# A change to a kernel

A Trainium2 kernel in raw Bass. Each change is traced through the code before it is run; then its result is given, and at the end why.

## The inputs

The reference program's inputs, by name, type and shape:

~~~text
L0_attn_X: float32 [4, 512, 512]
L0_attn_ln_w: float32 [512]
L0_attn_ln_b: float32 [512]
L0_attn_W_in: float32 [512, 1536]
L0_attn_W_out: float32 [512, 512]
L0_ffn_gate_w: float32 [512, 64]
L0_ffn_bias: float32 [64]
L0_ffn_w_gate: float32 [64, 512, 192]
L0_ffn_w_up: float32 [64, 512, 192]
L0_ffn_w_down: float32 [64, 192, 512]
L0_ffn_ws_gate: float32 [512, 192]
L0_ffn_ws_up: float32 [512, 192]
L0_ffn_ws_down: float32 [192, 512]
~~~

## The kernel

This version passes the check below. Parts that the changes do not touch are left out, as marked.

~~~python
from contextlib import ExitStack
import concourse.bass as bass
import numpy as np
from concourse import mybir
F32 = mybir.dt.float32
F32R = mybir.dt.float32r
U32 = mybir.dt.uint32
ALU = mybir.AluOpType
ACT = mybir.ActivationFunctionType
AX = mybir.AxisListType.X
D = 512
T = 2048
NT = 16
B = 4
S = 512
NH = 16
DH = 32
E = 64
# ... lines 19 to 24 left out
ROW = D + E
EPS = 1e-5
BIG = 3.0e38
# ... lines 28 to 33 stand in the diff
NP = 8
C_ID, C_TK, C_N = 0, 128, 272
def shape_constants():
# ... lines 37 to 42 left out
    ang = np.repeat((np.arange(S, dtype=np.float32)[:, None] * inv[None, :]).astype(np.float32), 2, axis=-1)
    r = np.zeros((DH, 2, S), np.float32)
# ... lines 45 to 55 left out
def macaron_kernel(nc, X_in, ln_w, ln_b, W_in, W_out, gate_w, bias, w_gate, w_up, w_down,
# ... lines 57 to 59 left out
    with ExitStack() as ctx:
        base = 16 * 1024 + 128
        names = {}
        def at(name, off, shape, dt=F32):
            names[name] = names.get(name, 0) + 1
            return nc.alloc_sbuf_tensor_at(f"{name}_{names[name]}", shape, dt, offset=base + off)
        def sem(name):
            return ctx.enter_context(nc.semaphore(name))
        X = at("X", 0, [128, NT, D])
# ... lines 69 to 73 left out
        ps = [ctx.enter_context(nc.psum_tensor(f"ps{i}", [128, 2, 512], F32)) for i in range(4)]
        def bank(i):
            return ps[i // 2][:, i % 2, :]
        s_x = [sem(f"s_x{g}") for g in range(4)]
        s_c, s_ln, s_fw, s_gw = sem("s_c"), sem("s_ln"), sem("s_fw"), sem("s_gw")
        s_wqk, s_wv, s_rp, s_wo = sem("s_wqk"), sem("s_wv"), sem("s_rp"), sem("s_wo")
        ya_d, yb_d, yc_d = [nc.dram_tensor(n, [T, D], F32, kind="Internal").ap() for n in ("ya_d", "yb_d", "yc_d")]
        AW = 156 * KB
        wqk = at("wqk", AW, [128, 2, 4, 2, 128], F32R)
        wv = [at("wv", AW + 16 * KB, [128, 4, D], F32R), at("wv", 131 * KB, [128, 4, D], F32R)]
        wout = at("wout", AW + 24 * KB, [128, 4, D])
        rp = at("rp", AW + 32 * KB, [128, 2, S])
        AT = 35 * KB
        St = [at("St", AT + 16 * KB * j, [98, 2, 4, S], F32R) for j in range(3)]
        xT = [at("xT", AT + 48 * KB + 8 * KB * j, [128, 4, S], F32R) for j in range(2)]
        V = [at("V", AT + 64 * KB + 8 * KB * j, [128, 4, D]) for j in range(2)]
# ... lines 90 to 95 stand in the diff
        t2 = at("t2", o + 4 * KB, [128, 2, S])
        ZH = [at("ZH", o + 8 * KB + 2 * KB * j, [128, D]) for j in range(2)]
# ... lines 98 to 105 left out
        OP, NM = [at("sm", o + 608 + 64 * j, [128, NT]) for j in range(2)]
        VEa, SQa, TMa = [at("sm", AW + 48 * KB + 128 * j, [128, 2, NT]) for j in range(3)]
# ... lines 108 to 114 stand in the diff
        s_m = [sem(f"s_m{j}") for j in range(3)]
        a_ones, a_add, a_fill = sem("a_ones"), sem("a_add"), sem("a_fill")
        a_bs, a_mv, a_ve, a_ln, a_sq, a_rs, a_stat = [sem("a_" + x) for x in ("bs", "mv", "ve", "ln", "sq", "rs", "stat")]
        a_zh, a_xz, a_tt, a_xF, a_xh, a_xT = [sem("a_" + x) for x in ("zh", "xz", "tt", "xF", "xh", "xT")]
        a_Vmm, a_V, a_P, a_shuf, a_rot, a_cos, a_qk = [sem("a_" + x) for x in ("Vmm", "V", "P", "shuf", "rot", "cos", "qk")]
# ... lines 120 to 127 stand in the diff
        s_dn = [sem(f"s_dn{r}") for r in range(NR)]
        s_xn = [sem(f"s_xn{r}") for r in range(8)]
# ... lines 130 to 134 left out
        f_bs, f_mv, f_ve, f_ln, f_sq, f_rs, f_xn, f_tr, f_xT, f_lg = [sem("f_" + x) for x in (
            "bs", "mv", "ve", "ln", "sq", "rs", "xn", "tr", "xT", "lg")]
# ... lines 137 to 139 left out
        f_bT, f_bTs, f_gt, f_gu, f_sg, f_h, f_d, f_ev = [sem("f_" + x) for x in ("bT", "bTs", "gt", "gu", "sg", "h", "d", "ev")]
        class Ffn:
            def __init__(f, n, y, ring_at, gw_at, ws_at, A1, A2):
                f.n, f.y = n, y
                f.ring = [(at("gu", g * KB, [128, 4, 4, F]), at("wd", d * KB, [128, 3, D])) for g, d in ring_at]
                f.gw = at("gw", gw_at * KB, [128, 4, E])
                f.wsgu = at("wsgu", ws_at * KB, [128, 2, 4, F])
                f.wsd = at("wsd", (ws_at + 6) * KB, [128, 2, D])
                A1, A2 = A1 * KB, A2 * KB
                f.xnT = at("xnT", A1, [128, 4, T])
                f.XN = at("XN", A1 + 32 * KB, [128, 4, D])
# ... lines 151 to 191 left out
        f1 = Ffn(0, (ya_d, yb_d), [(g, g + 12) for g in (46, 64, 82, 100, 0, 166)] + [(18, 184), (190, 158)], 35, 36, 118, 158)
        f2 = Ffn(1, (o_rows, yc_d), [(36, 48), (107, 119), (125, 137), (143, 18), (0, 12), (165, 177), (183, 24), (54, 157)], 66, 56, 67, 157)
        def stored(e, f, i):
            n = len(f.xn)
            e.wait_ge(s_xn[i % n], 32 * f.n + 16 * (i // n + 1))
        def scattered(e, f, x):
            e.wait_ge(s_out[x % 2], 16 * (E // 2 * f.n + x // 2 + 1))
        has = {}
        turned = []
        def turn(e, who, empty, value):
            has[who] = (len(turned) + 1) % 2
            if len(turned) >= 2:
                e.wait_ge(*turned[-2])
            turned.append((empty, value))
            return bank(has[who])
        def pe_tile(e, f, i):
            e.wait_ge(f_xn, 16 * f.n + i + 1)
            if f.n == 0 and i == 0:
                e.wait_ge(s_c, 32)
            bk = turn(e, (f.n, "xT", i), f_xT, 16 * f.n + i + 1)
# ... lines 212 to 223 left out
        def pe_shared_up(e, f, gq, parts=(0, 1, 2)):
# ... lines 225 to 235 left out
            if 1 in parts:
                for c in range(4):
                    for w, o in ((gate, 0), (up, 64)):
                        t = e.matmul(bank(br)[o:o + 64, :], w[:, c, 128:F], x[:, c, :], start=(c == 0), stop=(c == 3),
                                     tile_position=(0, o), skip_group_check=True)
# ... lines 241 to 244 left out
        def pe_shared_down(e, f, gq, pairs=(0, 1)):
            h = f.hTs[gq % 2]
            for r in pairs:
# ... lines 248 to 257 left out
                e.matmul(bank(0), h[0:64, 1, a], f.wsd[0:64, 1, :], start=False, stop=True, tile_position=(0, 0),
                         skip_group_check=True).then_inc(f_dn, 1)
                e.matmul(bank(1), h[64:128, 1, b], f.wsd[64:128, 1, :], start=True, stop=False, tile_position=(64, 0),
                         skip_group_check=True)
                e.matmul(bank(1), h[:, 0, b], f.wsd[:, 0, :], start=False, stop=True, skip_group_check=True).then_inc(f_dn, 1)
# ... lines 263 to 269 left out
        def pe_first(e, f):
            e.wait_ge(f_fst, f.n + 1)
            e.transpose(bank(4)[0:CAP, 0:E], f.first[:, :], cst[0:E, C_ID:C_ID + E]).then_inc(f_fT, 1)
# ... lines 273 to 295 left out
        def pe_gate_up(e, f, q):
# ... lines 297 to 303 left out
            for m in range(2):
                bk = ps[1 + q % 2 * 2][:, m, :]
                for j in range(3):
                    for c in range(4):
                        for k in range(2):
                            t = e.matmul(bk[64 * k:64 * k + 64, CAP * j:CAP * j + CAP], gu[:, 2 * k + m, c, j:F:3],
                                         f.bufT[(2 * q + k) % 4][:, c, :], start=(c == 0), stop=(c == 3),
                                         tile_position=(0, 64 * k), skip_group_check=True)
                t.then_inc(f_gu, 1)
        def pe_down(e, f, q):
# ... lines 314 to 320 left out
            for j in range(3):
                for k in range(2):
                    p = slice(64 * k, 64 * k + 64)
                    t = e.matmul(bank(4 + k)[0:CAP, :], f.h[q % 2][p, CAP * j:CAP * j + CAP], wd[p, j, :], start=(j == 0),
                                 stop=(j == 2), tile_position=(64 * k, 0), skip_group_check=True)
                    if j == 2:
                        t.then_inc(f_d, 1)
# ... lines 328 to 337 left out
        def pe_atile(e, i):
            e.wait_ge(a_zh, i + 1)
            bk = turn(e, ("xF", i), a_xF, i + 1)
            for c in range(4):
                t = e.transpose(bk[:, 128 * c:128 * c + 128], ZH[i % 2][:, c:D:4], ident)
            t.then_inc(a_tt, 1)
        def pe_value(e, i, third):
            j = i % 4
# ... lines 346 to 352 stand in the diff
                c, (x, y) = n // 3, parts[n % 3]
                t = e.matmul(bk, xT[y][:, c, 128 * j:128 * j + 128], wv[x][:, c, :], start=(n == 0), stop=(n == 11))
            if third == 2:
                t.then_inc(a_Vmm, 1)
        def pe_project(e, u, k, third):
            b = u // 4
# ... lines 359 to 379 stand in the diff
            e.wait_ge(a_lse, u + 1)
            bk = turn(e, ("mh", u), a_mhl, u + 1)
            for qt in range(4):
                t = e.transpose(bk[0:4, 128 * qt:128 * qt + 128], Ls[:, qt, :], ident)
            t.then_inc(a_rows, 1)
        def pe_expo(e, u, j):
            d, hl, kt = St[u % 3], j % 4, j // 4
            n = 16 * u + j
            if j == 0:
                for h in range(4):
# ... lines 390 to 395 stand in the diff
                     start=True, stop=True).then_inc(a_ST, 1)
        def pe_weigh(e, u, kt):
# ... lines 398 to 401 left out
            for hl in range(4):
                n = 16 * u + 4 * kt + hl
                h = 4 * (u % 4) + hl
                e.wait_ge(a_exp, n + 1)
                t = e.matmul(bank(6)[32 * hl:32 * hl + 32, :], V[b % 2][:, kt, DH * h:DH * h + DH], PT[n % NP][:, :],
                             start=(kt == 0), stop=(kt == 3), tile_position=(0, 32 * hl), skip_group_check=True)
            t.then_inc(a_pv, 1)
        def pe_result(e, i, cs=range(4)):
            b, j = i // 4, i % 4
            if 0 in cs:
                if j == 0:
                    e.wait_ge(s_wo, 16)
                turn(e, ("x2", i), a_x2, i + 1)
            bk = bank(has["x2", i])
            for c in cs:
                if j == 0:
                    e.wait_ge(a_dr, 4 * b + c + 1)
                t = e.matmul(bk, cT[(4 * b + c) % 5][:, 128 * j:128 * j + 128], wout[:, c, :], start=(c == 0), stop=(c == 3))
            if 3 in cs:
                t.then_inc(a_O, 1)
# ... lines 422 to 435 stand in the diff
        def scores_at(j):
            return [s for s in range(16) if (j == 0 or s * 13 > 16 * (j - 1)) and s * 13 <= 16 * j]
        filled = []
        def pe_fill(e):
            filled.append(1)
            bk = turn(e, ("fill", len(filled)), a_fill, len(filled))
            e.matmul(bk[:, 0:C_N], ident, cst[:, :], start=True, stop=True).then_inc(a_fill, 1)
        def pe_busy(e, n):
            for _ in range(n):
                e.matmul(bank(2)[:, 0:C_N], ident, cst[:, :], start=True, stop=True)
        def pe_attention(e):
            pe_busy(e, 25)
# ... lines 448 to 454 stand in the diff
                    pe_logits(e, f2, 11)
                for j in range(16):
                    if u == NU - 1 and 2 <= j < 14:
                        pe_tile(e, f2, j - 2)
                    if u == NU - 1 and 6 <= j:
                        for i in {14: (8, 9), 15: (10,)}.get(j, (j - 6,)):
                            pe_logits(e, f2, i)
                    if nxt:
                        for s in scores_at(j):
                            pe_scores(e, u + 1, s)
                    if now and j >= 3:
                        pe_expo(e, u, j - 3)
                    if back and j < 3:
# ... lines 468 to 485 stand in the diff
                        e.wait_ge(a_exp, 16 * NU)
                        pe_shared_up(e, f2, 0, (0,))
                    if j in T_AT[:len(new)]:
                        pe_atile(e, new[T_AT.index(j)])
                    for h, at_ in ((0, FIRST), (1, SECOND)):
                        if j in at_:
                            third = at_.index(j)
                            if val is not None:
                                pe_value(e, val + h, third)
                            if result_of(u, h) is not None:
                                pe_result(e, result_of(u, h), ((0, 1), (2,), (3,))[third])
# ... lines 497 to 502 left out
                    if nxt and j == 15:
                        pe_rows(e, u + 1)
                    if u == NU and j in (8, 10, 12, 14):
                        pe_result(e, u - 4 + (j - 8) // 2)
        def pe_warm(e, n):
            for _ in range(n):
                e.matmul(bank(7), X[:, 0, 0:128], X[:, 0, :], start=True, stop=True)
# ... lines 510 to 547 left out
        def act_tile(e, f, i):
            e.wait_ge(f_tr, 16 * f.n + i + 1)
            if f.n and i == 0:
                e.wait_ge(a_ST, 16 * (NU - 1))
                e.wait_ge(a_Vmm, NT)
                e.wait_ge(a_P, 2 * NU)
            e.copy(f.xnT[:, :, 128 * i:128 * i + 128],
                   bank(has[f.n, "xT", i]).rearrange("p (c t) -> p c t", c=4)).then_inc(f_xT, 1)
# ... lines 556 to 560 left out
        def act_shared_down(e, f, gq, js=range(4)):
            for j in js:
                i = 4 * gq + j
                e.wait_ge(f_dn, 16 * f.n + i + 1)
                if i < 4:
                    stored(e, f, NT - len(f.xn) + i)
                else:
                    e.wait_ge(s_ys[i % 4], 64 * f.n + 16 * (i // 4))
                e.activation(f.XN[:, i % 4, :], bank(i % 2), ACT.Copy, scale=0.5).then_inc(f_shc, 1)
# ... lines 570 to 578 stand in the diff
            SC, W = f.R[0][:, :, :], f.R[5][:, :, :]
# ... lines 580 to 589 left out
            e.dma_start(f.xn_d[:, D:ROW].rearrange("(i p) e -> p i e", p=128), W).then_inc(s_w, 16)
# ... lines 591 to 593 left out
        def act_experts(e, f):
            for st in range(E // 2 + 1):
                if st < E // 2:
                    for x in (2 * st, 2 * st + 1):
                        e.wait_ge(f_bT, 64 * f.n + x + 1)
                        if st >= 2:
                            e.wait_ge(f_gu, 64 * f.n + 2 * (st - 2) + 2)
                        e.copy(f.bufT[x % 4][:, :, :], bank(x % 2)[:, 0:4 * CAP].rearrange("p (c t) -> p c t", c=4)).then_inc(f_bTs, 1)
                        if x >= 8:
                            e.wait_ge(f_ev, 64 * f.n + x - 7)
                        e.copy(f.gt[:, x % 8:x % 8 + 1], f.buf[x % NB][:, D + x:D + x + 1]).then_inc(f_gt, 1)
                q = st - 1
                if q >= 0:
                    e.wait_ge(f_gu, 64 * f.n + 2 * q + 1)
# ... lines 608 to 619 left out
        def act_atile(e, i):
# ... lines 621 to 623 left out
            if i >= 4:
                e.wait_ge(a_xT, i - 3)
            for c in range(4):
                t = e.activation(xF[i % 4][:, c, :], bank(has["xF", i])[:, 128 * c:128 * c + 128], ACT.Identity,
                                 bias=lnb[:, c:c + 1], scale=lnw[:, c:c + 1])
            t.then_inc(a_xF, 1)
        def act_split(e, u, k):
            e.wait_ge(a_qk, 2 * u + k + 1)
            if k == 0 and u:
                for h in range(4):
                    e.wait_ge(s_st[(u - 1) % 3][h], 48 * ((u - 1) // 3 + 1))
            e.copy(hi(k), lo(k)).then_inc(a_hi, 1)
        def act_scores(e, u, j):
            hl, qt = j // 4, j % 4
            n = 16 * u + j
            bk = bank((4, 5, 7)[n % 3])
            e.wait_ge(a_max, n + 1)
            e.activation(bk, bk, ACT.Exp, bias=Mx[:, qt, hl:hl + 1], accum_out=Dn[:, qt, hl:hl + 1]).then_inc(a_den, 1)
        def act_log(e, u):
            e.wait_ge(a_den, 16 * u + 16)
            if u:
                e.wait_ge(a_lse, u)
            e.activation(Ln[:, :, :], Dn[:, :, :], ACT.Ln).then_inc(a_log, 1)
        def act_expo(e, u, j):
            n = 16 * u + j
# ... lines 649 to 654 stand in the diff
            if u >= 3:
                e.wait_ge(a_ST, 16 * (u - 2))
            for j in range(2):
                e.dma_start(St[u % 3][96 + j:97 + j, 0, :, :].bitcast(F32), mh[:, j, :].bitcast(F32)).then_inc(s_m[u % 3], 16)
        def stack(e, u, hs=range(4)):
            e.wait_ge(a_lo, 2 * u + 2)
            if u >= 3:
                e.wait_ge(a_ST, 16 * (u - 2))
            for j in hs:
                for s_, x in enumerate((slice(1, 3), slice(1, 4, 2), slice(0, 3, 2))):
                    e.dma_start(St[u % 3][32 * s_:32 * s_ + 32, :, j, :].bitcast(F32),
                                HL[32 * j:32 * j + 32, x, :].bitcast(F32)).then_inc(s_st[u % 3][j], 16)
        def act_attention(e):
            e.preload_act_table(ACT.Sqrt)
            act_stats(e, 0)
# ... lines 670 to 676 stand in the diff
                    if u == NU - 2 and j == 9:
                        act_root(e, f2, 0)
                    if u == NU - 1 and 2 <= j < 14:
# ... lines 680 to 684 left out
                    if nxt:
                        for s in scores_at(j):
                            act_scores(e, u + 1, s)
                    if far and j in S_AT:
# ... lines 689 to 702 stand in the diff
            e.dma_start(lnw[:, :], ln_w.rearrange("(p c) -> p c", c=4)).then_inc(s_ln, 16)
            e.dma_start(lnb[:, :], ln_b.rearrange("(p c) -> p c", c=4)).then_inc(s_ln, 16)
# ... lines 705 to 720 stand in the diff
            for r in range(2):
# ... lines 722 to 760 left out
        def dve_tile(e, f, i):
            e.wait_ge(f_rs, f.rooted(i))
            n = len(f.xn)
            if i >= n:
                e.wait_ge(f_xT, 16 * f.n + i - n + 1)
                stored(e, f, i - n)
            e.tensor_scalar(f.xn[i % n].rearrange("p (c q) -> p c q", c=4), X[:, i, :].rearrange("p (q c) -> p c q", c=4),
                            f.MV[:, i, 0:1], f.RS[:, i:i + 1], ALU.subtract, ALU.mult).then_inc(f_xn, 1)
        def pairs(ap, r):
            return ap.rearrange("p (a b t) -> p a b t", a=2, b=2)[:, :, r, :]
        def dve_shared_mul(e, f, gq):
# ... lines 772 to 777 left out
            e.tensor_tensor(f.hTs[gq % 2][:, 0, :], f.sgs[:, 0, :], bank(bu), ALU.mult)
            for r in range(2):
                t = e.tensor_tensor(pairs(f.hTs[gq % 2][64 * r:64 * r + 64, 1, :], r), pairs(f.sgs[0:64, 1, :], r),
# ... lines 781 to 789 stand in the diff
            e.tensor_copy(wqk[:, 0, :, :, :], qkr[:, :, :, :]).then_inc(w_hi, 1)
        def dve_route(e, f):
# ... lines 792 to 799 left out
            def part(ap, o, m, j):
# ... lines 801 to 808 stand in the diff
            h1, l1 = part(P1, 0, 128, 4), part(P1, 512, 128, 4)
# ... lines 810 to 817 left out
            e.tensor_tensor(u2, l1[:, :, 0::2], l1[:, :, 1::2], ALU.max).then_inc(f_step, 1)
# ... lines 819 to 824 stand in the diff
            e.wait_ge(f_step, 15 * f.n + 5)
# ... lines 826 to 887 left out
            e.tensor_scalar(f.tokf[:, :], bank(4)[0:CAP, 0:E], float(T), float(T), ALU.is_gt, ALU.mult).then_inc(f_tokd, 1)
            e.wait_ge(f_tokd, 2 * f.n + 1)
            e.scalar_tensor_tensor(out=f.tok[:, :], in0=f.tokf[:, :], scalar=float(T), in1=bank(4)[0:CAP, 0:E],
                                   op0=ALU.add, op1=ALU.subtract).then_inc(f_tokd, 1)
        def dve_experts(e, f):
            for q in range(E // 2 + 1):
                if q < E // 2:
                    if q >= 2:
                        e.wait_ge(f_d, 64 * f.n + 2 * (q - 2) + 2)
# ... lines 897 to 902 stand in the diff
                        e.wait_ge(f_gt, 64 * f.n + x + 1)
                        if x >= NO:
                            scattered(e, f, x - NO)
                        elif x == 4:
                            for r in range(4):
                                e.wait_ge(s_ys[r], 64 * f.n + 64)
                        e.tensor_scalar(f.osb[x % NO][:, :], bank(4 + x % 2)[0:CAP, :], f.gt[:, x % 8:x % 8 + 1],
                                        None, ALU.mult).then_inc(f_ev, 1)
        def dve_stat(e, i):
            if i < 4:
                e.wait_ge(s_y0[i], 32)
                e.tensor_tensor(X[:, i, :], X[:, i, :], Y1[:, i, :], ALU.add).then_inc(a_add, 1)
            else:
                e.wait_ge(a_mv, i - 3)
            e.wait_ge(a_add, i + 1)
            e.bn_stats(BSa[:, i % 4, :], X[:, i, :]).then_inc(a_bs, 1)
            e.wait_ge(a_bs, i + 1)
            e.bn_aggr(MVa[:, i, :], BSa[:, i % 4, :]).then_inc(a_mv, 1)
        def dve_spreads(e, k):
            g = slice(4 * k, 4 * k + 4)
# ... lines 923 to 932 left out
        def dve_center(e, i):
# ... lines 934 to 936 left out
            e.tensor_scalar(ZH[i % 2][:, :], X[:, i, :], MVa[:, i, 0:1], RSa[:, 1, i:i + 1], ALU.subtract, ALU.mult).then_inc(a_zh, 1)
        def dve_halve(e, i):
            b, cols = i // 4, slice(128 * (i % 4), 128 * (i % 4) + 128)
            if b and i % 4 == 0:
                e.wait_ge(a_P, 8 * b)
                e.wait_ge(a_Vmm, 4 * b)
            e.wait_ge(a_xF, i + 1)
            e.tensor_copy(xT[0][:, :, cols], xF[i % 4][:, :, :]).then_inc(a_xh, 1)
            e.wait_ge(a_xh, i + 1)
            e.tensor_tensor(xT[1][:, :, cols], xF[i % 4][:, :, :], xT[0][:, :, cols].bitcast(F32), ALU.subtract).then_inc(a_xT, 1)
        def dve_value(e, i):
            b, j = i // 4, i % 4
            e.wait_ge(a_Vmm, i + 1)
            if b >= 2 and j == 0:
                e.wait_ge(a_pv, 4 * (4 * b - 5) + 4)
            e.tensor_copy(V[b % 2][:, j, :], bank(has["V", i])).then_inc(a_V, 1)
        def dve_project(e, u, k):
            bk = bank(has["P", u, k])
            e.wait_ge(a_P, 2 * u + k + 1)
            if u:
                e.wait_ge(a_qk, 2 * (u - 1) + k + 1)
            e.stream_shuffle(t2[:, k, :], bk, [i ^ 1 for i in range(32)]).then_inc(a_shuf, 1)
            if u == 0 and k == 0:
                e.wait_ge(s_rp, 16)
# ... lines 961 to 966 stand in the diff
            e.tensor_tensor(t2[:, k, :], t2[:, k, :], rp[:, 1, :], ALU.mult).then_inc(a_rot, 1)
            e.wait_ge(a_rot, 2 * u + k + 1)
            e.wait_ge(a_cos, 2 * u + k + 1)
            e.tensor_tensor(lo(k), lo(k), t2[:, k, :], ALU.add).then_inc(a_qk, 1)
        def rest(e, u, k):
            e.wait_ge(a_hi, 2 * u + k + 1)
            e.tensor_tensor(HL[:, 3 * k, :], lo(k), hi(k).bitcast(F32), ALU.subtract).then_inc(a_lo, 1)
        def dve_scores(e, u, j):
            hl, qt = j // 4, j % 4
            n = 16 * u + j
            e.wait_ge(a_sc, n + 1)
            if j == 0 and u:
                e.wait_ge(a_lse, u)
                e.wait_ge(a_den, 16 * u)
            e.tensor_reduce(Mx[:, qt, hl:hl + 1], bank((4, 5, 7)[n % 3]), AX, ALU.max, negate=True).then_inc(a_max, 1)
        def dve_lse(e, u):
            e.wait_ge(a_log, u + 1)
            if u:
                e.wait_ge(a_rows, u)
            e.tensor_tensor(Ls[:, :, :], Mx[:, :, :], Ln[:, :, :], ALU.subtract).then_inc(a_lse, 1)
        def dve_drain(e, u):
# ... lines 988 to 990 left out
            e.tensor_copy(cT[u % 5][:, :], bank(6)).then_inc(a_dr, 1)
        def dve_rows(e, u):
# ... lines 993 to 995 left out
            e.tensor_copy(mh[:, 0, :], bank(has["mh", u])[0:4, :]).then_inc(a_mhh, 1)
            e.wait_ge(a_mhh, u + 1)
            e.tensor_tensor(mh[:, 1, :], bank(has["mh", u])[0:4, :], mh[:, 0, :].bitcast(F32), ALU.subtract).then_inc(a_mhl, 1)
        def dve_result(e, i):
# ... lines 1000 to 1002 left out
            e.tensor_tensor(X[:, i, :], X[:, i, :], bank(has["x2", i]), ALU.add).then_inc(a_x2, 1)
        def dve_attention(e):
            for i in range(4):
                dve_stat(e, i)
# ... lines 1007 to 1010 left out
            dve_halve(e, 0)
# ... lines 1012 to 1018 stand in the diff
                    if u == NU - 2 and j == 8:
                        dve_spread(e, f2, 0)
                    if u == NU - 2 and j == 11:
                        dve_root(e, f2, 0, False)
                    if u == NU - 2 and j > 11:
# ... lines 1024 to 1029 stand in the diff
                        for s in scores_at(j):
                            dve_scores(e, u + 1, s)
                    if nxt and j == 15:
                        dve_lse(e, u + 1)
                    if back and j == 7:
# ... lines 1035 to 1058 stand in the diff
                    if val is not None and j in (10, 14):
                        dve_value(e, val + (10, 14).index(j))
                    if j in (10, 14) and result_of(u, (10, 14).index(j)) is not None:
                        dve_result(e, result_of(u, (10, 14).index(j)))
                    if j + 1 in T_AT[:len(new)]:
                        dve_center(e, new[T_AT.index(j + 1)])
                    if new_halves(u) is not None and j in H_AT:
                        dve_halve(e, new_halves(u) + H_AT.index(j))
                    if j == 11 and u + 3 < NU:
                        dve_weights(e, u + 3)
                    if u == NU and j in (8, 10, 12, 14):
                        dve_result(e, u - 4 + (j - 8) // 2)
                        dve_moments(e, f2, u - 4 + (j - 8) // 2)
                    if u == NU and j == 12:
# ... lines 1073 to 1075 left out
        def dve(e):
# ... lines 1077 to 1079 left out
            for g in range(4):
# ... lines 1081 to 1085 left out
                    dve_spread(e, f1, k)
                if g < 3:
# ... lines 1088 to 1096 stand in the diff
            dve_route(e, f2)
            dve_experts(e, f2)
        def gather(e, f, x):
# ... lines 1100 to 1102 left out
            elif x == 0:
# ... lines 1104 to 1106 left out
                for i in range(NT - len(f.xn), NT):
                    stored(e, f, i)
# ... lines 1109 to 1144 left out
        def pool_add(e, i):
            if i % 4 == 0:
                e.wait_ge(s_yx[i // 4], 32)
            e.tensor_tensor(X[:, i, :], X[:, i, :], Y1[:, i, :], ALU.add).then_inc(a_add, 1)
        def pool_weights(e, u):
# ... lines 1150 to 1180 stand in the diff
                    if j - 14 in range(len(new)):
                        pool_residual(e, new[j - 14])
# ... lines 1183 to 1196 left out
        def load(e, f, q):
            load_up(e, f, q)
            load_down(e, f, q)
        def load_up(e, f, q):
            gu = f.ring[q % NR][0]
            x = slice(2 * q, 2 * q + 2)
            for c in (slice(0, 2), slice(2, 4)):
# ... lines 1204 to 1220 left out
        def store_xn(e, f, i):
            e.wait_ge(f_xn, 16 * f.n + i + 1)
            e.dma_start(f.xn_d[128 * i:128 * i + 128, 0:D], f.xn[i % len(f.xn)]).then_inc(s_xn[i % len(f.xn)], 16)
        def sp_experts(e, f):
            e.wait_ge(f_kT, f.n + 1)
            e.wait_ge(s_w, 16 * f.n + 16)
            load(e, f, NR - 3)
            e.wait_ge(f_tokd, 2 * f.n + 2)
            e.wait_ge(f_hs, 4 * f.n + 4)
            if f.n:
                load_up(e, f, NR - 2)
# ... lines 1232 to 1237 stand in the diff
                    load_up(e, f, q)
                if q > NR:
                    e.wait_ge(f_d, 64 * f.n + 2 * (q - 1 - NR) + 2)
                    load_down(e, f, q - 1)
        def fetch(e, u):
# ... lines 1243 to 1253 stand in the diff
                e.dma_start(x[:, 4 * g:4 * g + 4, :], y[512 * g:512 * g + 512, :].rearrange("(i p) d -> p i d", p=128)).then_inc(s_yx[g], 16)
        def sp_attention(e):
            for i in range(4):
                for y, x in ((ya_d, X), (yb_d, Y1)):
                    e.dma_start(x[:, i, :], y[128 * i:128 * i + 128, :]).then_inc(s_y0[i], 16)
# ... lines 1259 to 1265 stand in the diff
                            store_xn(e, f2, i)
                    if u == NU - 1 and 5 <= j < 14:
                        store_xn(e, f2, j - 2)
                    if j == 6 and u + 3 < NU:
# ... lines 1270 to 1279 stand in the diff
                        e.wait_ge(a_ST, 16 * (NU - 1))
# ... lines 1281 to 1287 left out
        def sp(e):
            for g in range(4):
                e.dma_start(X[:, 4 * g:4 * g + 4, :],
                            x_rows[512 * g:512 * g + 512, :].rearrange("(i p) d -> p i d", p=128)).then_inc(s_x[g], 16)
                if g == 0:
# ... lines 1293 to 1306 stand in the diff
            sp_experts(e, f1)
# ... lines 1308 to 1311 left out
            for i in range(12, NT):
                store_xn(e, f2, i)
            e.wait_ge(a_O, NT)
            for q in range(3):
                load(e, f2, q)
            e.wait_ge(s_y, 128)
            for q in (3, 4):
                load(e, f2, q)
# ... lines 1320 to 1342 left out
~~~

## The check

Each version is built for the chip and then run in the instruction-level simulator with its race detector on. The run must end, and the outputs must be finite and agree with the reference within bounds. A version can fail by a data race, a semaphore race, a deadlock, NaN or inf, wrong values, a read of memory that it has not written, or a refusal by the build. The simulator fills memory that was never written with NaN and refuses most reads of bytes that still belong to an earlier tile.

## Change 1, to the kernel above

~~~diff
--- before.py
+++ after.py
@@ -28,6 +28,7 @@
 KB = 1024
 NR, NB, NO = 8, 6, 8
 NU = 4 * B
+NDIR = 4
 R_MASK, R_V8, R_REP, R_KEY = 12, 13, 14, 15
 R_SEL, R_SELW, R_WTS = 1, 2, 3
 MARK = 2.0e38
@@ -90,6 +91,7 @@
         PT = [at("PT", AT + 80 * KB + 2 * KB * j, [128, S]) for j in range(NP)]
         Y1 = at("Y1", AT + 16 * KB, [128, NT, D])
         HL = at("HL", AT + 104 * KB, [128, 4, S], F32R)
+        HX = at("HX", AT + 104 * KB, [128, 4, S])
         o = AW + 36 * KB
         cT = [at("cT", AT + 112 * KB + 2 * KB * j, [128, S]) for j in range(4)] + [at("cT", o + 12 * KB, [128, S])]
         mh = at("mh", o, [4, 2, S], F32R)
@@ -108,7 +110,7 @@
         def hi(k):
             return HL[:, 1 + k, :]
         def lo(k):
-            return HL[:, 3 * k, :].bitcast(F32)
+            return HX[:, 3 * k, :]
         s_y0 = [sem(f"s_y0{i}") for i in range(4)]
         s_yx = [sem(f"s_yx{g}") for g in range(4)]
         s_st = [[sem(f"s_st{j}_{h}") for h in range(4)] for j in range(3)]
@@ -120,8 +122,9 @@
         a_hi, a_lo, a_sc, a_max, a_den, a_log, a_lse = [sem("a_" + x) for x in ("hi", "lo", "sc", "max", "den", "log", "lse")]
         a_rows, a_mhh, a_mhl = [sem("a_" + x) for x in ("rows", "mhh", "mhl")]
         a_ST, a_exp, a_pv, a_dr, a_O, a_x2 = [sem("a_" + x) for x in ("ST", "exp", "pv", "dr", "O", "x2")]
-        qk0 = at("qk0", 35 * KB, [128, 4, 2, 128])
-        v0 = at("v0", 39 * KB, [128, 4, D])
+        wq = [at("wq", (100 + 8 * u) * KB, [128, 2, 4, 2, 128], F32R) for u in range(2)]
+        wqr = [at("wqr", (104 + 8 * u) * KB, [128, 4, 2, 128]) for u in range(2)]
+        v0 = at("v0", 35 * KB, [128, 4, D])
         qkr = at("qkr", AW + 4 * KB, [128, 4, 2, 128])
         w_hi, w_lo = sem("w_hi"), sem("w_lo")
         s_gu = [sem(f"s_gu{r}") for r in range(NR)]
@@ -346,7 +349,7 @@
             if third == 0:
                 e.wait_ge(a_xT, i + 1)
                 if i == 0:
-                    e.wait_ge(w_lo, 2)
+                    e.wait_ge(w_lo, 3)
                 turn(e, ("V", i), a_V, i + 1)
             bk = bank(has["V", i])
             for n in range(4 * third, 4 * third + 4):
@@ -359,21 +362,34 @@
             if third == 0:
                 if k == 0:
                     e.wait_ge(a_xT, 4 * b + 4)
-                    e.wait_ge(w_lo, u + 2 if u else 1)
-                turn(e, ("P", u, k), a_cos, 2 * u + k + 1)
+                    e.wait_ge(w_lo, u + 2 if u > 1 else u + 1)
+                if u == 1:
+                    has["P", u, k] = (3, 6)[k]
+                else:
+                    turn(e, ("P", u, k), a_cos, 2 * u + k + 1)
+            w = wqk if u > 1 else wq[u]
             bk = bank(has["P", u, k])
             for n in range(4 * third, 4 * third + 4):
                 c, (x, y) = n // 3, parts[n % 3]
-                t = e.matmul(bk, wqk[:, x, c, k, :], xT[y][:, c, :], start=(n == 0), stop=(n == 11))
+                t = e.matmul(bk, w[:, x, c, k, :], xT[y][:, c, :], start=(n == 0), stop=(n == 11))
             if third == 2:
                 t.then_inc(a_P, 1)
         def pe_scores(e, u, j):
             d, hl, qt = St[u % 3], j // 4, j % 4
             n = 16 * u + j
-            if qt == 0:
+            if n < NDIR:
+                e.wait_ge(a_lo, 2)
+            elif qt == 0:
                 e.wait_ge(s_st[u % 3][hl], 48 * (u // 3 + 1))
             if n >= 3:
                 e.wait_ge(a_den, n - 2)
+            if n < NDIR:
+                p = slice(32 * hl, 32 * hl + 32)
+                for m, (x, y) in enumerate(((1, 2), (1, 3), (0, 2))):
+                    t = e.matmul(bank((4, 5, 7)[n % 3]), HL[p, x, 128 * qt:128 * qt + 128], HL[p, y, :], start=(m == 0),
+                                 stop=(m == 2), tile_position=(32 * hl, 0), skip_group_check=True)
+                t.then_inc(a_sc, 1)
+                return
             e.matmul(bank((4, 5, 7)[n % 3]), d[0:96, 0, hl, 128 * qt:128 * qt + 128], d[0:96, 1, hl, :],
                      start=True, stop=True).then_inc(a_sc, 1)
         def pe_rows(e, u):
@@ -390,6 +406,8 @@
                     e.wait_ge(s_st[u % 3][h], 48 * (u // 3 + 1))
                 e.wait_ge(s_m[u % 3], 32 * (u // 3 + 1))
                 e.wait_ge(a_ones, min(u, 2) + 1)
+                if u == 0:
+                    e.wait_ge(a_cos, 4)
             if n >= 2:
                 e.wait_ge(a_exp, n - 1)
             e.matmul(bank(2 + j % 2), d[0:98, 1, hl, 128 * kt:128 * kt + 128], d[0:98, 0, hl, :],
@@ -422,14 +440,14 @@
         S_AT, T_AT, H_AT = (5, 8), (6, 10), (7, 9, 11, 13)
         FIRST, SECOND = (7, 8, 9), (11, 12, 13)
         MOMENTS = {6: (0, 1), 7: (2, 3), 10: (4, 5), 11: (6, 7), 14: (8, 9, 10, 11)}
-        SPREADS, NORMS, ROOTS = ((-2, 12), (1, 2), (4, 2)), ((-2, 13), (1, 3), (4, 3)), ((-1, 2), (1, 5), (4, 5))
+        SPREADS, NORMS, ROOTS = ((0, 0), (1, 2), (4, 2)), ((0, 2), (1, 3), (4, 3)), ((0, 4), (1, 5), (4, 5))
         STATS = {0: 8, 3: 12}
         def new_tiles(u):
-            return (4, 5) if u == -1 else (u + 6,) if 0 <= u and u + 6 < NT else ()
+            return (2 * u + 4, 2 * u + 5) if u < 2 else (u + 6,) if u + 6 < NT else ()
         def new_halves(u):
             return u + 3 if u > 0 and u % 4 == 1 and u + 3 < NT else None
         def new_values(u):
-            v = u + 2 if u > 0 and u % 4 == 2 else u + 3 if u > 0 and u % 4 == 3 else None
+            v = 2 if u == 0 else u + 2 if u % 4 == 2 else u + 3 if u > 0 and u % 4 == 3 else None
             return v if v is not None and v < NT else None
         def result_of(u, h):
             return u - 4 - u % 4 + 2 * (u % 4) + h if 4 <= u < NU and u % 4 < 2 else None
@@ -448,7 +466,20 @@
             for i in range(4):
                 pe_atile(e, i)
                 pe_busy(e, (2, 1, 1, 4)[i])
-            for u in range(-2, NU + 1):
+            for u in range(2):
+                for k in range(2):
+                    for third in range(3):
+                        pe_project(e, u, k, third)
+            for third in range(3):
+                pe_value(e, 0, third)
+            for j in range(16):
+                pe_scores(e, 0, j)
+                if j % 2:
+                    pe_busy(e, 1)
+            for third in range(3):
+                pe_value(e, 1, third)
+            pe_rows(e, 0)
+            for u in range(NU + 1):
                 now, nxt, far, back = 0 <= u < NU, 0 <= u + 1 < NU, 0 <= u + 2 < NU, 0 <= u - 1 < NU
                 new, val = new_tiles(u), new_values(u)
                 if u == NU:
@@ -468,18 +499,9 @@
                         pe_expo(e, u - 1, j + 13)
                     if far and j < 6:
                         pe_project(e, u + 2, j // 3, j % 3)
-                    if u == NU - 2 and j < 14 or u == NU - 1 and j < 3 or u in (0, 1) and j in FIRST + SECOND:
+                    if u == NU - 2 and j < 14 or u == NU - 1 and j < 3 or u == 1 and j in FIRST + SECOND:
                         pe_fill(e)
                         pe_fill(e)
-                    if u == -2 and j in (8, 9):
-                        for third in range(3):
-                            pe_value(e, j - 8, third)
-                    if u == -2 and j == 15:
-                        pe_busy(e, 5)
-                    if u == -1 and j in (6, 7, 9, 11, 13, 15):
-                        pe_busy(e, 1)
-                    if u == -1 and 8 <= j < 14:
-                        pe_value(e, (j - 2) // 3, (j - 2) % 3)
                     if back and j == 6:
                         pe_weigh(e, u - 1, 3)
                     if u == NU and j == 6:
@@ -570,9 +592,10 @@
                 e.wait_ge(f_shc, 16 * f.n + i + 1)
                 e.dma_start(f.y[1][128 * i:128 * i + 128, :], f.XN[:, i % 4, :]).then_inc(s_ys[i % 4], 16)
         def act_first_weights(e):
+            for u in range(2):
+                e.wait_ge(s_wqk, 32 * u + 32)
+                e.copy(wq[u][:, 0, :, :, :], wqr[u][:, :, :, :]).then_inc(w_hi, 1)
             e.wait_ge(f_d, E)
-            e.wait_ge(s_wqk, 32)
-            e.copy(wqk[:, 0, :, :, :], qk0[:, :, :, :]).then_inc(w_hi, 1)
             e.wait_ge(s_wv, 16)
             e.copy(wv[0][:, :, :], v0[:, :, :]).then_inc(w_hi, 1)
         def act_route(e, f):
@@ -649,6 +672,8 @@
             e.wait_ge(a_ST, n + 1)
             if n >= NP:
                 e.wait_ge(a_pv, (n - NP) // 4 + 1)
+            elif n == 0:
+                e.wait_ge(a_P, 4)
             e.activation(PT[n % NP][:, :], bank(2 + j % 2), ACT.Exp).then_inc(a_exp, 1)
         def fill(e, u):
             e.wait_ge(a_mhl, u + 1)
@@ -670,7 +695,16 @@
             e.preload_act_table_set("natural_log_exp_and_others")
             for i in range(4):
                 act_atile(e, i)
-            for u in range(-2, NU + 1):
+            for k in range(2):
+                act_split(e, 0, k)
+            stack(e, 0, (1, 3))
+            for j in range(16):
+                act_scores(e, 0, j)
+                if j in (10, 13):
+                    act_split(e, 1, (10, 13).index(j))
+            act_log(e, 0)
+            fill(e, 0)
+            for u in range(NU + 1):
                 now, nxt, far, back = 0 <= u < NU, 0 <= u + 1 < NU, 0 <= u + 2 < NU, 0 <= u - 1 < NU
                 new = new_tiles(u)
                 for j in range(16):
@@ -689,14 +723,10 @@
                         act_split(e, u + 2, S_AT.index(j))
                     if (u, j) in NORMS:
                         act_stats(e, 1 + NORMS.index((u, j)))
-                    if u == -2 and j == 9:
-                        stack(e, 0, (1, 3))
                     if j in T_AT[:len(new)]:
                         act_atile(e, new[T_AT.index(j)])
                     if nxt and j == 14:
                         act_log(e, u + 1)
-                    if u == -1 and j == 15:
-                        fill(e, 0)
         def act(e):
             e.dma_start(cst[:, :], consts).then_inc(s_c, 16)
             e.dma_start(biasb[:, :], bias.partition_broadcast(128)).then_inc(s_c, 16)
@@ -705,16 +735,20 @@
             act_root(e, f1, 0)
             for i in range(4):
                 act_tile(e, f1, i)
+                store_xn(e, f1, i)
             act_root(e, f1, 1)
             act_root(e, f1, 2)
             for i in range(4, 8):
                 act_tile(e, f1, i)
+                store_xn(e, f1, i)
             act_root(e, f1, 3)
             for i in range(8, 12):
                 act_tile(e, f1, i)
+                store_xn(e, f1, i)
             e.preload_act_table(ACT.Sigmoid)
             for i in range(12, 16):
                 act_tile(e, f1, i)
+                store_xn(e, f1, i)
             act_route(e, f1)
             act_experts(e, f1)
             act_first_weights(e)
@@ -781,9 +815,12 @@
                                     pairs(bank(br)[64:128, :], r), ALU.mult)
             t.then_inc(f_hs, 1)
         def dve_first_weights(e):
-            e.wait_ge(w_hi, 1)
-            e.tensor_tensor(wqk[:, 1, :, :, :], qk0[:, :, :, :], wqk[:, 0, :, :, :].bitcast(F32), ALU.subtract).then_inc(w_lo, 1)
-            e.wait_ge(w_hi, 2)
+            for u in range(2):
+                e.wait_ge(w_hi, u + 1)
+                e.tensor_tensor(wq[u][:, 1, :, :, :], wqr[u][:, :, :, :], wq[u][:, 0, :, :, :].bitcast(F32),
+                                ALU.subtract).then_inc(w_lo, 1)
+        def dve_value_weights(e):
+            e.wait_ge(w_hi, 3)
             e.tensor_tensor(wv[1][:, :, :], v0[:, :, :], wv[0][:, :, :].bitcast(F32), ALU.subtract).then_inc(w_lo, 1)
         def dve_weights(e, u):
             e.wait_ge(s_wqk, 32 * u + 32)
@@ -801,8 +838,6 @@
                 return flat(ap)[:, o:o + m * j].rearrange("p (m j) -> p m j", j=j)
             if not f.n:
                 e.wait_ge(s_c, 32)
-                for i in range(NT - 4, NT):
-                    stored(e, f, i)
             e.wait_ge(f_sc, f.n + 1)
             e.tensor_tensor(SB, SC, biasb[:, :].unsqueeze(1).to_broadcast([128, NT, E]), ALU.add).then_inc(f_step, 1)
             s8 = grp(SB)
@@ -819,6 +854,9 @@
             e.wait_ge(f_step, 15 * f.n + 3)
             e.tensor_tensor(l2, l2, u2, ALU.max).then_inc(f_step, 1)
             e.wait_ge(f_step, 15 * f.n + 4)
+            if not f.n:
+                for i in range(NT - 4, NT):
+                    stored(e, f, i)
             e.tensor_tensor(h3, h2[:, :, 0], h2[:, :, 1], ALU.max)
             e.tensor_tensor(l3, h2[:, :, 0], h2[:, :, 1], ALU.min)
             e.tensor_tensor(u3, l2[:, :, 0], l2[:, :, 1], ALU.max).then_inc(f_step, 1)
@@ -897,6 +935,8 @@
                     e.wait_ge(f_gu, 64 * f.n + 2 * q + 2)
                     e.wait_ge(f_sg, 32 * f.n + q + 1)
                     e.tensor_tensor(f.h[q % 2][:, :], f.sg[q % 2][:, :], ps[1 + q % 2 * 2][:, 1, 0:3 * CAP], ALU.mult).then_inc(f_h, 1)
+                if q == E // 2 and not f.n:
+                    dve_first_weights(e)
                 if q:
                     for x in (2 * q - 2, 2 * q - 1):
                         e.wait_ge(f_d, 64 * f.n + x + 1)
@@ -961,6 +1001,8 @@
             if u and k == 0:
                 for h in range(4):
                     e.wait_ge(s_st[(u - 1) % 3][h], 48 * ((u - 1) // 3 + 1))
+            if u == 1 and k == 0:
+                e.wait_ge(a_sc, NDIR)
             e.tensor_tensor(lo(k), bk, rp[:, 0, :], ALU.mult).then_inc(a_cos, 1)
         def rotate(e, u, k):
             e.wait_ge(a_shuf, 2 * u + k + 1)
@@ -1012,7 +1054,22 @@
             dve_center(e, 3)
             for i in range(1, 4):
                 dve_halve(e, i)
-            for u in range(-2, NU + 1):
+            for k in range(2):
+                dve_project(e, 0, k)
+                rotate(e, 0, k)
+            for k in range(2):
+                rest(e, 0, k)
+            dve_value(e, 0)
+            for j in range(16):
+                dve_scores(e, 0, j)
+                if j in (5, 7):
+                    dve_project(e, 1, (5, 7).index(j))
+                if j == 11:
+                    dve_weights(e, 2)
+            dve_lse(e, 0)
+            for i in range(4, 7):
+                dve_stat(e, i)
+            for u in range(NU + 1):
                 now, nxt, far, back = 0 <= u < NU, 0 <= u + 1 < NU, 0 <= u + 2 < NU, 0 <= u - 1 < NU
                 new, val = new_tiles(u), new_values(u)
                 for j in range(16):
@@ -1024,6 +1081,9 @@
                         dve_tile(e, f2, j - 12)
                     if now and j == 0:
                         dve_rows(e, u)
+                    if u == 0 and j == 0:
+                        dve_value(e, 1)
+                        dve_stat(e, 7)
                     if u == NU - 1 and 2 <= j < 10:
                         dve_tile(e, f2, j + 2)
                     if nxt:
@@ -1035,24 +1095,12 @@
                         dve_drain(e, u - 1)
                     if far and j in (3, 6):
                         dve_project(e, u + 2, (3, 6).index(j))
-                    if u == -2 and j in (3, 6):
-                        rotate(e, 0, (3, 6).index(j))
-                    if u == -2 and j == 7:
-                        for k in range(2):
-                            rest(e, 0, k)
-                    if u == -2 and j in (8, 9):
-                        dve_value(e, j - 8)
-                    if u == -2 and j in (8, 10):
-                        for i in range(j - 4, j - 2):
-                            dve_stat(e, i)
                     if u in STATS and j in (1, 4, 8, 12):
                         dve_stat(e, STATS[u] + (1, 4, 8, 12).index(j))
                     if (u, j) in SPREADS:
                         dve_spreads(e, 1 + SPREADS.index((u, j)))
                     if (u, j) in ROOTS:
                         dve_norms(e, 1 + ROOTS.index((u, j)))
-                    if u == -1 and j in (11, 14):
-                        dve_value(e, (j - 5) // 3)
                     if j == 3:
                         for i in MOMENTS.get(u, ()):
                             dve_moments(e, f2, i)
@@ -1088,9 +1136,9 @@
                     dve_root(e, f1, g + 1, False)
             dve_route(e, f1)
             dve_experts(e, f1)
-            dve_first_weights(e)
             for r in range(2):
                 scattered(e, f1, E - 2 + r)
+            dve_value_weights(e)
             dve_attention(e)
             dve_root(e, f2, 2)
             dve_tile(e, f2, 15)
@@ -1150,31 +1198,34 @@
             e.wait_ge(w_hi, u + 2)
             e.tensor_tensor(wqk[:, 1, :, :, :], qkr[:, :, :, :], wqk[:, 0, :, :, :].bitcast(F32), ALU.subtract).then_inc(w_lo, 1)
         def pool_attention(e):
-            e.wait_ge(w_lo, 2)
             e.memset(St[0][96:98, 1, :, :].bitcast(F32), 1.0).then_inc(a_ones, 1)
             e.wait_ge(a_ones, 1)
-            e.wait_ge(a_xT, 4)
+            e.wait_ge(a_lo, 2)
             for i in range(4, 8):
                 pool_add(e, i)
             e.wait_ge(a_add, 8)
+            for k in range(2):
+                rotate(e, 1, k)
+            for k in range(2):
+                rest(e, 1, k)
+            pool_weights(e, 2)
             e.memset(St[1][96:98, 1, :, :].bitcast(F32), 1.0).then_inc(a_ones, 1)
             e.wait_ge(a_ones, 2)
-            for u in range(-2, NU + 1):
+            for i in range(8, NT):
+                pool_add(e, i)
+            e.wait_ge(a_add, NT)
+            e.memset(St[2][96:98, 1, :, :].bitcast(F32), 1.0).then_inc(a_ones, 1)
+            e.wait_ge(a_ones, 3)
+            for u in range(NU + 1):
                 far = 0 <= u + 2 < NU
                 new = new_tiles(u)
                 for j in range(16):
-                    if far and j in (3, 6) and u > -2:
+                    if far and j in (3, 6):
                         rotate(e, u + 2, (3, 6).index(j))
-                    if far and j in S_AT and u > -2:
+                    if far and j in S_AT:
                         rest(e, u + 2, S_AT.index(j))
                     if j == 12 and u + 3 < NU:
                         pool_weights(e, u + 3)
-                    if u == -1 and j == 10:
-                        for i in range(8, NT):
-                            pool_add(e, i)
-                        e.wait_ge(a_add, NT)
-                        e.memset(St[2][96:98, 1, :, :].bitcast(F32), 1.0).then_inc(a_ones, 1)
-                        e.wait_ge(a_ones, 3)
                     if u == 1 and j == 15:
                         for i in range(4):
                             pool_residual(e, i)
@@ -1232,6 +1283,8 @@
             load_down(e, f, NR - 2)
             e.wait_ge(f_shc, 16 * f.n + NT)
             load(e, f, NR - 1)
+            if not f.n:
+                value_weights(e)
             for q in range(NR, E // 2 + 1):
                 if q < E // 2:
                     e.wait_ge(f_gu, 64 * f.n + 2 * (q - NR) + 2)
@@ -1243,11 +1296,13 @@
             w = W_in.rearrange("(p c) n -> p c n", c=4)
             for k in range(2):
                 o = D * k + 128 * (u % 4)
-                to = (qkr if u else qk0)[:, :, k, :]
+                to = (qkr if u > 1 else wqr[u])[:, :, k, :]
                 e.dma_start(to, w[:, :, o:o + 128]).then_inc(s_wqk, 16)
         def first_weights(e):
-            e.wait_ge(f_gu, 2 * 24 + 2)
+            e.wait_ge(f_d, 2 * 27 + 2)
             fetch(e, 0)
+            fetch(e, 1)
+        def value_weights(e):
             e.dma_start(v0[:, :, :], W_in.rearrange("(p c) n -> p c n", c=4)[:, :, 2 * D:3 * D]).then_inc(s_wv, 16)
         def again(e, g):
             for y, x in ((ya_d, X), (yb_d, Y1)):
@@ -1259,7 +1314,12 @@
             e.dma_start(rp[:, :, :], rope).then_inc(s_rp, 16)
             again(e, 1)
             again(e, 2)
-            for u in range(-2, NU + 1):
+            stack(e, 0, (2, 0))
+            fetch(e, 2)
+            again(e, 3)
+            e.dma_start(wout[:, :, :], W_out.rearrange("(c p) n -> p c n", c=4)).then_inc(s_wo, 16)
+            stack(e, 1)
+            for u in range(NU + 1):
                 for j in range(16):
                     if u == NU - 2 and j == 15:
                         for i in range(3):
@@ -1270,10 +1330,7 @@
                         e.wait_ge(a_P, 2 * (u + 2) + 2)
                         fetch(e, u + 3)
                     if j == 8 and 0 <= u + 2 < NU:
-                        stack(e, u + 2, range(4) if u > -2 else (0, 2))
-                    if u == -2 and j == 9:
-                        again(e, 3)
-                        e.dma_start(wout[:, :, :], W_out.rearrange("(c p) n -> p c n", c=4)).then_inc(s_wo, 16)
+                        stack(e, u + 2)
                     if j == 0 and 0 < u < NU:
                         fill(e, u)
                     if u == NU - 1 and j == 1:
@@ -1293,14 +1350,14 @@
                     load_router(e, f1)
                 if g == 1:
                     load_shared(e, f1)
+            load(e, f1, 0)
+            load(e, f1, 1)
             for g in range(4):
-                for i in range(4 * g, 4 * g + 4):
-                    store_xn(e, f1, i)
-                if g < 3:
-                    load(e, f1, g)
                 e.wait_ge(s_x[g], 16)
                 keep(e, f1, g)
+            load(e, f1, 2)
             load(e, f1, 3)
+            e.wait_ge(f_xn, NT)
             e.wait_ge(s_y, 64)
             load(e, f1, 4)
             load_up(e, f1, 6)
~~~

### Trace

1. Hunks in order.
- NDIR = 4. HX is an F32 tensor over HL's bytes, and lo(k) now goes through it.
- qk0 goes. wq[u] sits at 100+8u KB, wqr[u] at 104+8u KB, and v0 moves from 39 to 35 KB.
- PE: new w_lo thresholds, u=1 projections in banks 3 and 6, the first four scores read from HL, one a_cos wait, and a straight-line prologue in place of u=-2, -1.
- ACT: act_first_weights copies two weight sets, PT[0] waits for a_P, the prologue is unrolled, and store_xn for f1 moves here.
- DVE: weight split in two, dve_route's stored waits moved, an a_sc wait, unrolled prologue.
- Pool: the w_lo wait goes; rotate/rest for u=1 and memsets are unrolled.
- SP: value_weights is separate, fetch(0) and fetch(1) are issued together, ring loads come earlier, prologue unrolled.

2. Space of wq. [128,2,4,2,128] at four bytes is 8 KB, so the sets occupy 100–108 and 108–116 KB; each wqr is the upper 4 KB. These lie on f1 ring slot 3 (gu 100–112, wd 112–118 with F=192). Its last user is q=27. `e.wait_ge(f_d, 2 * 27 + 2)` waits for 56, the end of q=27's down matmuls, so the slot is free.

3. v0 at 35–43 KB lies on gw (35), wsgu (36–42) and the first KB of wsd (42–46). value_weights follows `e.wait_ge(f_shc, 16 * f.n + NT)`, which is 16, after the last shared down matmul was evacuated. The shared weights are closed.

4. Later tenants of 100–116: V[0] at 99–107, V[1] at 107–115, PT[0] at 115–117. dve_value(0) waits for a_Vmm 1, and PE issues both projections before that value matmul; the Trainium skill says matmuls complete in program order. PT[0] has `e.wait_ge(a_P, 4)`. Both reuses hold.

5. Pool's first memset loses w_lo 2. It writes St[0] index 1, bytes 43–51 KB, which v0 (35–43) no longer touches. Pool's last f1 scatters stand in left-out lines; that they follow the last evictions is not printed. stack(0) writes 35–43 only after a_lo 2, and DVE reaches that after dve_value_weights.

6. f1 stores. The same `s_xn[i % len(f.xn)]` is used; DVE rewrites a buffer only after stored(), so two stores on one of these semaphores cannot both be in flight. SP's load 4 at 0–18 KB overwrites X, and the new `e.wait_ge(f_xn, NT)` plus s_y 64 stands before it. Where xn and the router buffers lie is left out, so earlier loads 0–3 and the moved stored waits cannot be judged.

7. The four DMAs of the first weights. The printed fetch is, for k in 0, 1, `e.dma_start(to, w[:, :, o:o + 128]).then_inc(s_wqk, 16)`. first_weights runs `fetch(e, 0)` and then `fetch(e, 1)` with no wait between. SP thus puts four DMAs in flight, all adding 16 to s_wqk:
- A0 and A1 fill wqr[0],
- B0 and B1 fill wqr[1].
ACT does `e.wait_ge(s_wqk, 32 * u + 32)`, so at u=0 it waits for 32 and copies wqr[0].

Can 32 come from anything other than A0+A1? The Trainium skill's DMA page says completion is not FIFO per issuing engine, and that two DMAs in flight on one semaphore let a threshold pass before the earlier one has landed. A0 with B0 gives 32, as do partial counts from all four. ACT may then read wqr[0] while A1 still writes it.

8. Does another line close this? Before the copy, ACT has only act_experts' waits on f_bT, f_gu, f_ev and their like; none follows these DMAs. DVE's w_hi wait is downstream of the ACT copy. SP waits for nothing until later. In the version before, fetch(1) came at u=-2, j=6 behind `e.wait_ge(a_P, 2 * (u + 2) + 2)`, which is a_P 2. That implied w_lo 1, w_hi 1 and s_wqk 32 already observed. The removed prologue iteration took that gate with it. Elsewhere the kernel gives each concurrent group its own semaphore (s_x[g], s_yx[g], s_st[j][h]) and waits for its full total; here it does not. The suspicion stands.

9. fetch(2), for comparison, follows stack(0), which waits for a_lo 2. That needs act_split(0), later on ACT than its wait for 64. So the u=1 wait counts only the four and is exact; dve_weights(2) waits for 96, the full total. Only the wait for 32 is ambiguous.

10. Weight counters. w_hi runs 1, 2 (wq), 3 (wv), 4 (dve_weights(2)); pool_weights(2) waits for u+2=4. w_lo runs 1, 2, 3, then 4 from Pool; pe_project(2) waits for 4. DVE at q=32 waits for w_hi 1 and 2 before its last evictions. ACT needs f_ev at most 56 there, and DVE has evicted 62 by then. SP needs f_d 56, which PE reaches. No cycle results.

11. Direct scores. n=0..3 are hl=0, K=32 rows 0–31 at tile (0,0), after a_lo 2. DVE's write of lo(0) for u=1 waits for a_sc 4, and hi follows through a_qk. Banks 3 and 6: expo at u=0 waits for a_cos 4 before writing bank 3, and pe_weigh's exp wait carries the same order to bank 6. HX and HL share bytes exactly, so the values agree.

12. Middle and end. From u=0 on, rotations, stacks and fetches keep their old gates: fetch(3) at u=0 waits for a_P 6, so one fetch is in flight. Y1 tiles 0–7 under St[1] are consumed before stack(1), through DVE's adds and Pool's order ahead of a_lo 4.

13. Weighing. Step 7 does not depend on an unseen line: the wait for 32 on s_wqk can be met by different increments on a shared counter. The unordered read of wqr[0] is its consequence, so a data race report is the second possibility. The race exists in every build of this program, even where timing delivers the right bytes. The forecast is a failure as a semaphore race at act_first_weights, u=0.

Verdict before the run: it fails with a semaphore race (chance of passing: 12 in 100).

### Result

The version failed with a semaphore race.

~~~text
SemaphoreRace: Activation (I-9951) waits for semaphore $108 s_wqk >= 32, which can be met by SP (I-8712) (incremented it to 16), SP (I-8713) (incremented it to 32) and also by SP (I-8714) (incremented it to 48), SP (I-8715) (incremented it to 64): on hardware the wait may pass after either.
~~~

## Trying a fix

Step 7 found it: SP I-8712 and I-8713 are A0 and A1, I-8714 and I-8715 are B0 and B1, and Activation I-9951 waits for 32 on `s_wqk`. The wait must count all four; waiting for 64 does so and keeps both fetches in flight.

~~~diff
--- before.py
+++ after.py
@@ -594,5 +594,5 @@
         def act_first_weights(e):
             for u in range(2):
-                e.wait_ge(s_wqk, 32 * u + 32)
+                e.wait_ge(s_wqk, 64)
                 e.copy(wq[u][:, 0, :, :, :], wqr[u][:, :, :, :]).then_inc(w_hi, 1)
             e.wait_ge(f_d, E)
~~~

Four DMAs add exactly 64, so the wait ends only when both sets have landed. `fetch(e, 2)` is issued after `a_lo` 2, which depends on later ACT work, so its increments come after this wait. The fetches need only `f_d` 56, so no cycle appears. The remaining risk is a hidden second fault, likely around the moved `stored` waits, whose buffer addresses are left out. Chance of passing: 77 in 100.

The patched version failed with a data race.

~~~text
RaceCondition: Serialization hazard (Pool instruction with Q7 core 6 writing SBUF partitions 96-111 then Pool instruction with Q7 core 0 writing SBUF partitions 96-111): the earlier instruction is Pool instruction #148 and engine Pool is only synchronized with Pool instructions through #145 when the current instruction issues; two Q7 cores both reading, or both writing, the same 16 SBUF partitions at the same time can corrupt data and hang the Pool engine (seen on trn2 hardware). Make the Pool engine wait for the earlier instruction's completion before it issues the current one.
Earlier instruction:
I-15411 :  PL TensorTensor wait:S[w_hi]>=4 out=[dt.float32r@wqk_1_54_set+1024:[[2048, 128], [1, 1024]]] in=[dt.float32@qkr_1_107_set:[[1024, 128], [1, 1024]], dt.float32@wqk_1_54_set:[[2048, 128], [1, 1024]]] op=AluOpType.subtract  update:S[w_lo]++1
Current instruction:
[cut]
~~~

### A second try, on top of the first

The run shows no semaphore race on `s_wqk`; a fault that it hid now shows. I-15411, Pool #148, is the subtraction of `pool_weights(e, 2)`, which adds 1 to `w_lo` and covers 128 partitions. The current instruction is cut, but a Pool write whose core 0 holds partitions 96-111 fits `memset(St[1][96:98]...)`, the next line. There the cores are counted from partition 96, so core 6 of the subtraction and core 0 of the memset meet. The change unrolled `pool_weights(e, 2)` between `e.wait_ge(a_add, 8)` and that memset; before, nothing but that wait stood in front of it. A repair must wait for #148 itself: `w_lo` 4, three from DVE and one from Pool. Moving the subtraction below would leave the `rest` pair unwaited. The memsets of St[0] and St[2] have `a_ones` and `a_add` waits around them.

~~~diff
--- before.py
+++ after.py
@@ -1210,4 +1210,5 @@
                 rest(e, 1, k)
             pool_weights(e, 2)
+            e.wait_ge(w_lo, 4)
             e.memset(St[1][96:98, 1, :, :].bitcast(F32), 1.0).then_inc(a_ones, 1)
             e.wait_ge(a_ones, 2)
~~~

DVE adds three to `w_lo` before `dve_weights(e, 2)`, and the fourth is the subtraction's own, so the wait counts all four; the fifth comes later from Pool. It also covers the earlier `rotate` and `rest` instructions. No cycle appears, since `w_hi` 4 does not depend on the memset. Left is a third hidden fault, likely near lines left out. Chance of passing: 77 in 100.

The patched version passed the check.

The pass confirms both edits together; no run tested the second alone, and the patched version was not run on a chip. The last message cuts the current instruction; that it is the memset of `St[1]` follows from the core numbers and the order of the code, and the pass with a wait directly before it bears this out. Both faults are cured. ACT's copy of `wqr[0]` now also waits for the second fetch. "The wait must count all four" is false: SP could wait for 32 between the fetches instead. "A repair must wait for #148 itself" is false too: the memset of St[1] and its wait for `a_ones` 2 could stand directly behind `e.wait_ge(a_add, 8)`, as before the change. No printed wait stands before the memset of St[0]; `e.wait_ge(a_ones, 1)` follows it.

## Why change 1 failed

Two rules decide the case. By the rule of step 7, completion is not FIFO per issuing engine, and DMAs in flight on one semaphore can fill each other's count. In the kernel before, `fetch(1)` stood behind `a_P` 2, which implied that the wait for 32 had passed. A chip could copy stale bytes of `wqr[0]` into the weights (not run).

The second rule concerns Pool. By the Trainium skill's GPSIMD page, consecutive Pool instructions are not a barrier between Q7 cores. A compute instruction counts its cores from the start partition of its operand, so one that starts at partition 96 gives those partitions to another core than one that starts at 0. Before the change the memset of `St[1]` followed the adds of tiles 4 to 7, and `e.wait_ge(a_add, 8)` had them complete. The change put the `rotate`, `rest` and `pool_weights` calls for the unrolled prologue after that wait, so it covers none of them. By the message, the waits inside them reach only #145, not the subtraction, #148.

The trace in hindsight. The forecast was right for the first failure, by the real cause. Steps 7 and 8 decided it, and step 9's totals of 64 and 96 hold. The trace missed the second fault, which the first one hid: step 1 lists the unrolled `rotate`, `rest` and memsets of Pool but leaves out `pool_weights(e, 2)`, and steps 5 and 12 follow parts of Pool's order, but none asks which Q7 core serves partitions 96 to 98 in the memset and in the work before it. Steps 5 and 6 left Pool's last scatters and the placement of the xn and router buffers open, because those lines are left out. The patched version keeps both places as they were, so its pass settles them for the checker only. The possible data race on `wqr[0]` is the same fault as the semaphore race and goes with the wait for 64.

To carry over. When a change issues DMAs together that used to be separated by a wait, recount every threshold on their shared semaphore: a threshold is safe only where each increment that it does not count is ordered after the wait, or after the increments that it counts. When it puts Pool work between a wait and an instruction whose start partition gives the same partitions to another Q7 core, check that a wait covers the work on those partitions.
